# A change to a kernel

A Trainium2 kernel in raw Bass for eight cores. Each change is traced through the code before it is run; then its result is given, and at the end why.

## The inputs

From the reference program:

~~~python
kernel_name = 'mk_dlrm_tower_d1_rec_r8_1a91f6'
~~~

The reference program's inputs, by name, type and shape, before any split over the cores:

~~~text
dense_ctx: float32 [2048, 16]
ids: int32 [2048, 32]
tbl_0: float32 [1000, 256]
tbl_1: float32 [12500, 256]
tbl_2: float32 [1250, 256]
tbl_3: float32 [12500, 256]
tbl_4: float32 [1000, 256]
tbl_5: float32 [1000, 256]
tbl_6: float32 [1000, 256]
tbl_7: float32 [1000, 256]
tbl_8: float32 [12500, 256]
tbl_9: float32 [1250, 256]
tbl_10: float32 [1000, 256]
tbl_11: float32 [1250, 256]
tbl_12: float32 [1000, 256]
tbl_13: float32 [1250, 256]
tbl_14: float32 [1250, 256]
tbl_15: float32 [12500, 256]
tbl_16: float32 [1250, 256]
tbl_17: float32 [12500, 256]
tbl_18: float32 [1250, 256]
tbl_19: float32 [1250, 256]
tbl_20: float32 [12500, 256]
tbl_21: float32 [1000, 256]
tbl_22: float32 [12500, 256]
tbl_23: float32 [12500, 256]
tbl_24: float32 [1250, 256]
tbl_25: float32 [1000, 256]
tbl_26: float32 [1250, 256]
tbl_27: float32 [1250, 256]
tbl_28: float32 [1250, 256]
tbl_29: float32 [1000, 256]
tbl_30: float32 [1000, 256]
tbl_31: float32 [1000, 256]
W_top1: float32 [512, 512]
b_top1: float32 [512]
W_top2: float32 [512, 256]
b_top2: float32 [256]
W_top3: float32 [256, 1]
~~~

## The kernel

This version passes the check below.

~~~python
from contextlib import ExitStack
import concourse.bass as bass
from concourse import mybir
from concourse.alu_op_type import AluOpType as ALU
NCORES = 8
P = 128
NFIELD = 32
NDIM = 256
NCHUNK = NDIM // P
NDENSE = 16
NSLOT = P // NFIELD
NPAIR = NFIELD * (NFIELD - 1) // 2
NCLASS = 2
NROW = NFIELD // NCLASS
SKEW = NFIELD + NCLASS
RUN = SKEW // 2
NPICK = P
SIZES = (16, 16, 16, 8, 8)
PARTS = ((0, 1), (2,), (3,), (4,))
PAIR = 2 * NFIELD
UNIT = 2
SINGLES = 2
ROUND = 4
RING = 16
AHEAD = 4
LOAD_BEHIND = (0, 2, 4, 6)
NHID = (4, 512, 256)
BATCH_BEFORE_DOTS = {"pick": 2}
BATCH_AFTER_DOTS = {"turn": 0, "features": 4}
LATE_BATCH_BEFORE_DOTS = {"pick": 2, "features": 7}
LATE_BATCH_AFTER_DOTS = {"turn": 0}
PART_BEFORE_DOTS = {"score": 12}
PART_AFTER_DOTS = {"layer1a": 4, "layer1b": 6, "flip": 8, "layer2": 10, "layer3": 14}
TILED_BEFORE_DOTS = {"score": 10}
TILED_AFTER_DOTS = {"layer1a": 4, "layer1b": 4, "flip": 6, "layer2": 8, "layer3": 12}
def pair_rows():
    rows = []
    for start in range(0, (NPAIR + NDENSE) // NCLASS, NPICK):
        for a in range(NCLASS):
            for feature in range(start, start + NPICK):
                n, k = divmod(feature, RUN)
                row, field = divmod(SKEW * n + k + 1, NFIELD)
                i, j = sorted((NCLASS * row + a, field))
                rows.append(NPAIR + n if i == j else i * (NFIELD - 1) - i * (i - 1) // 2 + j - i - 1)
    return rows
def batches():
    return [(sum(SIZES[:b]), n) for b, n in enumerate(SIZES)]
def part_ranges():
    starts = [first for first, n in batches()]
    return [(starts[p[0]], sum(SIZES[b] for b in p)) for p in PARTS]
def plan(ngroup):
    sizes = [UNIT] * ((ngroup - SINGLES) // UNIT) + [1] * SINGLES
    units = [(sum(sizes[:u]), n) for u, n in enumerate(sizes)]
    rounds = [(first, ROUND) for first in range(0, ngroup - ROUND, ROUND)] + [(ngroup - ROUND, ROUND - 1), (ngroup - 1, 1)]
    ends = [first + n for first, n in batches()]
    part_ends = [first + n for first, n in part_ranges()]
    last, last_part = len(ends) - 1, len(part_ends) - 1
    def stages_at(unit, of_batch, of_late_batch, of_part, of_tiled_part):
        first, n = unit
        at = [(stage, b) for b in range(last)
              for stage, after in (of_batch if b < last - 1 else of_late_batch).items()
              if first < ends[b] + after <= first + n]
        at += [(stage, p) for p in range(last_part - 1)
               for stage, after in (of_part if len(PARTS[p]) > 1 else of_tiled_part).items()
               if first < part_ends[p] + after <= first + n]
        return at
    stages = []
    for u, unit in enumerate(units):
        stages.append(("rows", u))
        stages += stages_at(unit, BATCH_BEFORE_DOTS, LATE_BATCH_BEFORE_DOTS, PART_BEFORE_DOTS,
                            TILED_BEFORE_DOTS)
        stages += [("dots", w) for w in (u - 1, u) if w >= 0 and (sum(units[w]) in ends) == (w == u)]
        stages += stages_at(unit, BATCH_AFTER_DOTS, LATE_BATCH_AFTER_DOTS, PART_AFTER_DOTS,
                            TILED_AFTER_DOTS)
    stages.append(("finish", last_part))
    return units, rounds, stages
def dlrm_tower(nc, early, table, consts, out):
    fp32 = mybir.dt.float32
    int32 = mybir.dt.int32
    uint32 = mybir.dt.uint32
    ACT = mybir.ActivationFunctionType
    ngroup = early.shape[1] - P - 1
    units, rounds, stages = plan(ngroup)
    batch = batches()
    nbatch, nunit = len(batch), len(units)
    last = nbatch - 1
    K1, nhid1, nhid2 = NHID
    M1 = nhid1 // P
    NHALF = K1 // NCLASS
    assert NHALF == 2 and NROW == NDENSE
    part = part_ranges()
    npart = len(part)
    last_part = npart - 1
    part_of = {b: p for p, of in enumerate(PARTS) for b in of}
    samples = [n * NSLOT for first, n in part]
    tiles = [P // n for n in samples]
    outs1 = [nhid1 // t for t in tiles]
    outs2 = [nhid2 // t for t in tiles]
    assert all(n * t == P for n, t in zip(samples, tiles))
    NXP = 2
    HALF_ROWS = NROW // NHALF
    unit_of_end = {first + n: u for u, (first, n) in enumerate(units)}
    round_ending = {unit_of_end[first + n]: r for r, (first, n) in enumerate(rounds)}
    round_of = {g: r for r, (first, n) in enumerate(rounds) for g in range(first, first + n)}
    batch_of = {g: b for b, (first, n) in enumerate(batch) for g in range(first, first + n)}
    ctx = ExitStack()
    with ctx:
        def sb(name, shape, dt=fp32):
            return ctx.enter_context(nc.sbuf_tensor(name, shape, dt))
        def pb(name, shape):
            return ctx.enter_context(nc.psum_tensor(name, shape, fp32))
        def sem(name):
            return ctx.enter_context(nc.semaphore(name))
        early_sb = sb("early_sb", [P, ngroup + 1 + P], int32)
        places_sb = early_sb[:, 0:ngroup + 1]
        ident = early_sb[:, ngroup + 1:].bitcast(fp32)
        row_of = sb("row_of", [P, ngroup], int32)
        rows = sb("rows", [P, ngroup, NDIM])
        rows_t = sb("rows_t", [P, RING, NCHUNK, P])
        dots = [sb(f"dots{b}", [P, NROW, NFIELD]) for b in range(nbatch)]
        square = [sb(f"square{b}", [P, 1 + NROW * SKEW]) for b in range(nbatch)]
        feat = sb("feat", [P, nbatch, NROW * RUN])
        consts_sb = sb("consts_sb", list(consts.shape))
        ncap = 1 + nbatch * NROW
        small_sizes = sorted({n for n in samples if n < P})
        widths = [ncap, M1, nhid2, nhid2, K1 * nhid1, M1 * nhid2]
        for n in small_sizes:
            widths += [nhid1 * n // P, nhid2 * n // P, nhid2 * n // P, n]
        starts = [sum(widths[:i]) for i in range(len(widths) + 1)]
        fields = [consts_sb[:, left:right] for left, right in zip(starts, starts[1:])]
        cap_dense, bias1_t, bias2, weight3, w1_flat, w2_flat = fields[0:6]
        small_parts = {n: fields[6 + 4 * i:10 + 4 * i] for i, n in enumerate(small_sizes)}
        w1_sb = w1_flat.rearrange("p (k n) -> p k n", n=nhid1)
        w2_sb = w2_flat.rearrange("p (k n) -> p k n", n=nhid2)
        feat_t = sb("feat_t", [P, K1, ngroup * NSLOT])
        sum1 = [sb(f"sum1_{p}", [P, outs1[p]]) for p in range(npart)]
        hid1 = [sb(f"hid1_{p}", [P, outs1[p]]) for p in range(npart)]
        weighed = [sb(f"weighed{p}", [P, outs2[p]]) for p in range(npart)]
        part_score = sb("part_score", [P, npart])
        y_row = sb("y_row", [1, ngroup * NSLOT])
        xp = [pb(f"xp{i}", [P, UNIT, NCHUNK, P]) for i in range(NXP)]
        gp = [pb(f"gp{i}", [P, ROUND * P]) for i in range(2)]
        mlp = [pb(f"mlp{i}", [P, nhid1]) for i in range(4)]
        early_loaded = sem("early_loaded")
        consts_loaded = sem("consts_loaded")
        row_of_ready = sem("row_of_ready")
        gathered = [sem(f"gathered{u}") for u in range(nunit)]
        transposed = sem("transposed")
        rows_t_act = sem("rows_t_act")
        rows_t_dve = sem("rows_t_dve")
        multiplied = sem("multiplied")
        dots_act = sem("dots_act")
        dots_dve = sem("dots_dve")
        turned = sem("turned")
        feat_ready = sem("feat_ready")
        first_ready = sem("first_ready")
        feat_transposed = sem("feat_transposed")
        feat_t_ready = sem("feat_t_ready")
        layer1_done = sem("layer1_done")
        sum1_ready = sem("sum1_ready")
        flipped = sem("flipped")
        hid1_ready = sem("hid1_ready")
        layer2_done = sem("layer2_done")
        part_score_ready = sem("part_score_ready")
        layer3_done = sem("layer3_done")
        y_ready = sem("y_ready")
        y_stored = sem("y_stored")
        def features_psum(b, h):
            return (xp[0][:, 0, 0, :], mlp[3][:, 0:P])[h] if b == last else mlp[1 + 2 * h][:, 0:P]
        def layer1_psum(p):
            return gp[0][:, 0:outs1[p]] if p == last_part else mlp[0][:, 0:outs1[p]]
        def flip_psum(p):
            return xp[0][:, 0, 0, 0:outs1[p]] if p == last_part else mlp[1][:, 0:outs1[p]]
        def layer2_psum(p):
            return xp[1][:, 0, 0, 0:outs2[p]] if p == last_part else mlp[2][:, 0:outs2[p]]
        def layer3_psum(p):
            return gp[1][0:1, 0:samples[p]] if p == last_part else mlp[3][0:1, 0:samples[p]]
        def sample_range(first, n):
            return slice(first * NSLOT, (first + n) * NSLOT)
        def rows_t_taken(engine, u):
            if u % 2 == 0:
                engine.wait_ge(rows_t_act, u // 2 + 1)
            else:
                engine.wait_ge(rows_t_dve, u // 2 + 1)
        def rows_t_at(u):
            first, n = units[u]
            return rows_t[:, first % RING:first % RING + n, :, :]
        def round_dots(r, slot):
            q = slice(NFIELD * slot, NFIELD * (slot + 1))
            first, n = rounds[r]
            b = batch_of[first]
            start = first - batch[b][0]
            block = gp[r % 2][q, 0:n * P].rearrange("p (g f) -> p g f", f=P)[:, :, q]
            return dots[b][q, start:start + n, :], block
        def rounds_upto(b):
            return sum(batch_of[first] <= b for first, n in rounds)
        def y_place(p):
            return y_row[0:1, sample_range(*part[p])]
        block = ctx.enter_context(nc.Block())
        @block.sync
        def _(sp):
            sp.dma_start(early_sb[:, :], early).then_inc(early_loaded, 16)
            for i, u in enumerate(LOAD_BEHIND):
                part = slice(i * P // len(LOAD_BEHIND), (i + 1) * P // len(LOAD_BEHIND))
                sp.wait_ge(gathered[u], 16 * units[u][1])
                sp.dma_start(consts_sb[part, :], consts[part, :]).then_inc(consts_loaded, 16)
            sp.wait_ge(y_ready, npart)
            sp.dma_start(out.rearrange("b w -> w b"), y_row[:, :]).then_inc(y_stored, 16)
            sp.wait_ge(y_stored, 16)
        @block.gpsimd
        def _(pool):
            pool.wait_ge(row_of_ready, 1)
            for u, (first, n) in enumerate(units):
                if u >= AHEAD:
                    pool.wait_ge(transposed, u - AHEAD + 1)
                for g in range(first, first + n):
                    pool.indirect_dma_start(
                        out=rows[:, g, :], out_offset=None, in_=table[:, :],
                        in_offset=bass.IndirectOffsetOnAxis(ap=row_of[:, g:g + 1].bitcast(uint32), axis=0),
                    ).then_inc(gathered[u], 16)
        @block.tensor
        def _(pe):
            def transpose_rows(u):
                first, n = units[u]
                pe.wait_ge(gathered[u], 16 * n)
                if u >= NXP:
                    rows_t_taken(pe, u - NXP)
                for h in range(n):
                    for c in range(NCHUNK):
                        done = nc.tensor.transpose(xp[u % NXP][:, h, c, :], rows[:, first + h, c * P:(c + 1) * P],
                                                   ident[:, :])
                done.then_inc(transposed, 1)
            def multiply_rows(u):
                first, n = units[u]
                rows_t_taken(pe, u)
                r = round_of[first]
                start = rounds[r][0]
                if first == start and r >= 2:
                    pe.wait_ge(dots_act, r - 1)
                    pe.wait_ge(dots_dve, r - 1)
                for g in range(first, first + n):
                    step = PAIR if batch_of[g] == last else P
                    for c in range(NCHUNK):
                        for q in range(0, P, step):
                            x = rows_t[:, g % RING, c, q:q + step]
                            at = (g - start) * P + q
                            done = nc.tensor.matmul(gp[r % 2][q:q + step, at:at + step], x, x,
                                                    start=(c == 0), stop=(c == NCHUNK - 1))
                if u in round_ending:
                    done.then_inc(multiplied, 1)
            def transpose_features(b, h):
                pe.wait_ge(feat_ready, b * NHALF + h + 1)
                pe.wait_ge(first_ready, b * NHALF + h + 1)
                if h == 0 and b > 0:
                    pe.wait_ge(feat_t_ready, b * NHALF)
                if h == 0 and b < last and part_of[b] > 0:
                    pe.wait_ge(y_ready, part_of[b])
                nc.tensor.transpose(features_psum(b, h), feat[:, b, h * NPICK:(h + 1) * NPICK],
                                    ident[:, :]).then_inc(feat_transposed, 1)
            def layer1_chunk(p, k):
                if k % NCLASS == 0:
                    pe.wait_ge(feat_t_ready, PARTS[p][-1] * NHALF + k // NCLASS + 1)
                n = samples[p]
                for j in range(tiles[p]):
                    done = nc.tensor.matmul(layer1_psum(p)[j * n:(j + 1) * n, :], feat_t[:, k, sample_range(*part[p])],
                                            w1_sb[:, k, j * outs1[p]:(j + 1) * outs1[p]],
                                            start=(k == 0), stop=(k == K1 - 1))
                if k == K1 - 1:
                    done.then_inc(layer1_done, 1)
            def flip(p):
                pe.wait_ge(sum1_ready, p + 1)
                for c in range(outs1[p] // P):
                    at = slice(c * P, (c + 1) * P)
                    done = nc.tensor.transpose(flip_psum(p)[:, at], sum1[p][:, at], ident[:, :])
                done.then_inc(flipped, 1)
            def layer2_bias(p):
                n = samples[p]
                for j in range(tiles[p]):
                    q = j * n
                    nc.tensor.matmul(layer2_psum(p)[q:q + n, :], ident[:, q:q + 1].broadcast_to([P, n]),
                                     bias2 if n == P else small_parts[n][1], start=True, stop=False)
            def layer2_chunks(p, chunks):
                n = samples[p]
                if 0 in chunks:
                    pe.wait_ge(hid1_ready, p + 1)
                for k in chunks:
                    had, c = divmod(k, M1 // tiles[p])
                    for j in range(tiles[p]):
                        done = nc.tensor.matmul(layer2_psum(p)[j * n:(j + 1) * n, :],
                                                hid1[p][:, c * P + had * n:c * P + (had + 1) * n],
                                                w2_sb[:, k, j * outs2[p]:(j + 1) * outs2[p]],
                                                start=False, stop=(k == M1 - 1))
                if M1 - 1 in chunks:
                    done.then_inc(layer2_done, 1)
            def layer3(p):
                pe.wait_ge(part_score_ready, p + 1)
                n = samples[p]
                nc.tensor.matmul(layer3_psum(p), part_score[:, p:p + 1], ident[:, :] if n == P else small_parts[n][3],
                                 start=True, stop=True).then_inc(layer3_done, 1)
            def finish(p):
                before = p - 1
                for k in range(K1):
                    layer1_chunk(before, k)
                for h in range(NHALF):
                    transpose_features(last, h)
                flip(before)
                for k in range(K1):
                    layer1_chunk(p, k)
                layer2_bias(before)
                layer2_chunks(before, range(0, M1 // 2))
                flip(p)
                layer2_bias(p)
                layer2_chunks(before, range(M1 // 2, M1))
                layer2_chunks(p, range(M1))
                layer3(before)
                layer3(p)
            pe.wait_ge(early_loaded, 16)
            for stage, at in stages:
                if stage == "rows":
                    transpose_rows(at)
                elif stage == "dots":
                    multiply_rows(at)
                elif stage == "features":
                    if at == 0:
                        pe.wait_ge(consts_loaded, 16 * len(LOAD_BEHIND))
                    for h in range(NHALF):
                        transpose_features(at, h)
                elif stage == "layer1a":
                    for k in range(0, K1 // 2):
                        layer1_chunk(at, k)
                elif stage == "layer1b":
                    for k in range(K1 // 2, K1):
                        layer1_chunk(at, k)
                elif stage == "flip":
                    flip(at)
                elif stage == "layer2":
                    layer2_bias(at)
                    layer2_chunks(at, range(M1))
                elif stage == "layer3":
                    layer3(at)
                elif stage == "finish":
                    finish(at)
        @block.scalar
        def _(act):
            def take_rows_t(u):
                if u % 2 == 0:
                    n = units[u][1]
                    act.wait_ge(transposed, u + 1)
                    nc.scalar.copy(rows_t_at(u), xp[u % NXP][:, 0:n, :, :]).then_inc(rows_t_act, 1)
            def take_dots(u):
                if u in round_ending:
                    r = round_ending[u]
                    act.wait_ge(multiplied, r + 1)
                    for slot in (0, 1):
                        done = nc.scalar.copy(*round_dots(r, slot))
                    done.then_inc(dots_act, 1)
            def pick(b):
                skewed = square[b][:, 2:2 + (NROW - 1) * SKEW].rearrange("p (r s) -> p r s", s=SKEW)
                run = feat[:, b, :].rearrange("p (r k) -> p r k", k=RUN)
                for h in range(NHALF):
                    act.wait_ge(turned, b * NHALF + h + 1)
                    r = slice(h * HALF_ROWS, min((h + 1) * HALF_ROWS, NROW - 1))
                    nc.scalar.copy(run[:, r, 1:], skewed[:, r, 0:RUN - 1]).then_inc(feat_ready, 1)
            def take_flip(p):
                act.wait_ge(flipped, p + 1)
                if samples[p] == P:
                    for c in range(M1):
                        at = slice(c * P, (c + 1) * P)
                        done = nc.scalar.activation(hid1[p][:, at], flip_psum(p)[:, at], ACT.Relu,
                                                    bias=bias1_t[:, c:c + 1])
                else:
                    done = nc.scalar.activation(hid1[p][:, :], flip_psum(p), ACT.Relu)
                done.then_inc(hid1_ready, 1)
            def take_layer3(p):
                act.wait_ge(layer3_done, p + 1)
                nc.scalar.copy(y_place(p), layer3_psum(p)).then_inc(y_ready, 1)
            def finish(p):
                pick(last)
                take_flip(p - 1)
                take_flip(p)
                take_layer3(p - 1)
                take_layer3(p)
            for stage, at in stages:
                if stage == "rows":
                    take_rows_t(at)
                elif stage == "dots":
                    take_dots(at)
                elif stage == "pick":
                    pick(at)
                elif stage == "flip":
                    take_flip(at)
                elif stage == "layer3":
                    take_layer3(at)
                elif stage == "finish":
                    finish(at)
        @block.vector
        def _(dve):
            def take_rows_t(u):
                if u % 2 == 1:
                    n = units[u][1]
                    dve.wait_ge(transposed, u + 1)
                    nc.vector.tensor_copy(rows_t_at(u), xp[u % NXP][:, 0:n, :, :]).then_inc(rows_t_dve, 1)
            def take_dots(u):
                if u in round_ending:
                    r = round_ending[u]
                    dve.wait_ge(multiplied, r + 1)
                    for slot in (2, 3):
                        done = nc.vector.tensor_copy(*round_dots(r, slot))
                    done.then_inc(dots_dve, 1)
            def turn(b):
                dve.wait_ge(dots_act, rounds_upto(b))
                dve.wait_ge(dots_dve, rounds_upto(b))
                if b == 0:
                    dve.wait_ge(consts_loaded, 16 * len(LOAD_BEHIND))
                for h in range(NHALF):
                    i = slice(h * NFIELD // NHALF, (h + 1) * NFIELD // NHALF)
                    nc.vector.transpose(
                        square[b][:, i.start * NROW:i.stop * NROW].rearrange("p (i g) -> p i g", g=NROW),
                        dots[b][:, :, i].rearrange("p g i -> p i g")).then_inc(turned, 1)
                skewed = square[b][:, 1:].rearrange("p (r s) -> p r s", s=SKEW)
                run = feat[:, b, :].rearrange("p (r k) -> p r k", k=RUN)
                for h in range(NHALF):
                    dve.wait_ge(turned, b * NHALF + h + 1)
                    r = slice(h * HALF_ROWS, (h + 1) * HALF_ROWS)
                    at = 1 + b * NROW
                    nc.vector.scalar_tensor_tensor(run[:, r, 0], skewed[:, r, 0], cap_dense[:, 0:1],
                                                   cap_dense[:, at + r.start:at + r.stop],
                                                   ALU.min, ALU.add).then_inc(first_ready, 1)
            def take_features(b, h):
                n = batch[b][1]
                dve.wait_ge(feat_transposed, b * NHALF + h + 1)
                mine = feat_t[:, h * NCLASS:(h + 1) * NCLASS, sample_range(*batch[b])]
                every = features_psum(b, h).rearrange("p (s a g) -> p a s g", a=NCLASS, g=NROW)
                nc.vector.tensor_copy(mine.rearrange("p a (s g) -> p a s g", g=n),
                                      every[:, :, :, 0:n]).then_inc(feat_t_ready, 1)
            def take_layer1(p):
                dve.wait_ge(layer1_done, p + 1)
                if samples[p] == P:
                    done = nc.vector.tensor_copy(sum1[p][:, :], layer1_psum(p))
                else:
                    done = nc.vector.tensor_tensor(sum1[p][:, :], layer1_psum(p), small_parts[samples[p]][0], ALU.add)
                done.then_inc(sum1_ready, 1)
            def take_score(p):
                dve.wait_ge(layer2_done, p + 1)
                nc.vector.scalar_tensor_tensor(weighed[p][:, :], layer2_psum(p), 0.0,
                                               weight3 if samples[p] == P else small_parts[samples[p]][2],
                                               ALU.max, ALU.mult,
                                               accum_out=part_score[:, p:p + 1]).then_inc(part_score_ready, 1)
            def finish(p):
                turn(last)
                take_layer1(p - 1)
                for h in range(NHALF):
                    take_features(last, h)
                take_layer1(p)
                take_score(p - 1)
                take_score(p)
            dve.wait_ge(early_loaded, 16)
            nc.vector.tensor_tensor(row_of[:, :], places_sb[:, 0:ngroup],
                                    places_sb[:, ngroup:].broadcast_to([P, ngroup]), ALU.add).then_inc(row_of_ready, 1)
            for b, (first, n) in enumerate(batch):
                if n < NROW:
                    nc.vector.memset(dots[b][:, n:, :], 0.0)
            for stage, at in stages:
                if stage == "rows":
                    take_rows_t(at)
                elif stage == "dots":
                    take_dots(at)
                elif stage == "turn":
                    turn(at)
                elif stage == "features":
                    for h in range(NHALF):
                        take_features(at, h)
                elif stage == "layer1b":
                    take_layer1(at)
                elif stage == "score":
                    take_score(at)
                elif stage == "finish":
                    finish(at)
def kernel(**inputs):
    import numpy as np
    import concourse.bacc as bacc
    from concourse.bass_utils import run_bass_kernel_spmd
    x = {name: np.asarray(a) for name, a in inputs.items()}
    tables = [x[f"tbl_{n}"] for n in range(NFIELD)]
    samples = x["ids"].shape[0] // NCORES
    groups = batches()
    starts = np.cumsum([0] + [t.shape[0] for t in tables[:-1]]).astype(np.int32)
    def by_partition(a):
        return np.ascontiguousarray(a.reshape(-1, P, a.shape[1]).transpose(1, 0, 2))
    b1, b2, w3 = x["b_top1"], x["b_top2"], x["W_top3"]
    small = [b1.reshape(-1, P).T, np.tile(b2.reshape(1, -1), (P, 1)), np.tile(w3.reshape(1, -1), (P, 1))]
    tiled = []
    for s in sorted({n * NSLOT for first, n in part_ranges() if n * NSLOT < P}):
        tiles = P // s
        tiled += [np.repeat(a.reshape(tiles, -1), s, axis=0) for a in (b1, b2, w3)]
        tiled.append(np.tile(np.eye(s, dtype=np.float32), (tiles, 1)))
    table = np.concatenate(tables, axis=0)
    shared = [np.concatenate(small, axis=1).astype(np.float32)]
    shared += [by_partition(a).reshape(P, -1) for a in (x["W_top1"][pair_rows()], x["W_top2"])]
    eye = np.eye(P, dtype=np.float32).view(np.int32)
    in_maps = []
    for c in range(NCORES):
        ids, dense = [], np.zeros((NSLOT, NCLASS, NROW, 1 + len(groups) * NDENSE), np.float32)
        dense[:, 0, :, 0] = np.finfo(np.float32).max
        for b, (first, n) in enumerate(groups):
            own = slice(c * samples + first * NSLOT, c * samples + (first + n) * NSLOT)
            ids.append(x["ids"][own].reshape(NSLOT, n, NFIELD).transpose(0, 2, 1).reshape(P, n))
            dense[:, 1, 0:n, 1 + b * NDENSE:1 + (b + 1) * NDENSE] = x["dense_ctx"][own].reshape(NSLOT, n, NDENSE)
        places = np.concatenate(ids + [np.tile(starts, NSLOT)[:, None]], axis=1)
        in_maps.append({"early": np.concatenate([places, eye], axis=1), "table": table,
                        "consts": np.concatenate([dense.reshape(P, -1), *shared, *tiled], axis=1)})
    nc = bacc.Bacc("TRN2", target_bir_lowering=False, num_devices=NCORES)
    aps = {name: nc.dram_tensor(name, a.shape, mybir.dt.from_np(a.dtype), kind="ExternalInput").ap()
           for name, a in in_maps[0].items()}
    out = nc.dram_tensor("y", (samples, 1), mybir.dt.float32, kind="ExternalOutput").ap()
    dlrm_tower(nc, aps["early"], aps["table"], aps["consts"], out)
    r = run_bass_kernel_spmd(nc, in_maps, core_ids=list(range(NCORES)))
    return np.concatenate([r.results[c]["y"] for c in range(NCORES)], axis=0)
~~~

## The check

Each version is built for the chip and then run in the instruction-level simulator with its race detector on. The run must end, and the outputs must be finite and agree with the reference within bounds. A version can fail by a data race, a semaphore race, a deadlock, NaN or inf, wrong values, a read of memory that it has not written, or a refusal by the build. The simulator fills memory that was never written with NaN and refuses most reads of bytes that still belong to an earlier tile.

## Change 1, to the kernel above

~~~diff
--- before.py
+++ after.py
@@ -20,7 +20,7 @@
 PAIR = 2 * NFIELD
 UNIT = 2
 SINGLES = 2
-ROUND = 4
+ROUND = 8
 RING = 16
 AHEAD = 4
 LOAD_BEHIND = (0, 2, 4, 6)
@@ -51,7 +51,8 @@
 def plan(ngroup):
     sizes = [UNIT] * ((ngroup - SINGLES) // UNIT) + [1] * SINGLES
     units = [(sum(sizes[:u]), n) for u, n in enumerate(sizes)]
-    rounds = [(first, ROUND) for first in range(0, ngroup - ROUND, ROUND)] + [(ngroup - ROUND, ROUND - 1), (ngroup - 1, 1)]
+    rounds = [(first, ROUND) for first in range(0, ngroup - ROUND, ROUND)]
+    rounds += [(ngroup - 8, 4), (ngroup - 4, 3), (ngroup - 1, 1)]
     ends = [first + n for first, n in batches()]
     part_ends = [first + n for first, n in part_ranges()]
     last, last_part = len(ends) - 1, len(part_ends) - 1
@@ -140,7 +141,7 @@
         y_row = sb("y_row", [1, ngroup * NSLOT])
         xp = [pb(f"xp{i}", [P, UNIT, NCHUNK, P]) for i in range(NXP)]
         gp = [pb(f"gp{i}", [P, ROUND * P]) for i in range(2)]
-        mlp = [pb(f"mlp{i}", [P, nhid1]) for i in range(4)]
+        mlp = [pb(f"mlp{i}", [P, nhid1]) for i in range(2)]
         early_loaded = sem("early_loaded")
         consts_loaded = sem("consts_loaded")
         row_of_ready = sem("row_of_ready")
@@ -166,15 +167,15 @@
         y_ready = sem("y_ready")
         y_stored = sem("y_stored")
         def features_psum(b, h):
-            return (xp[0][:, 0, 0, :], mlp[3][:, 0:P])[h] if b == last else mlp[1 + 2 * h][:, 0:P]
+            return xp[0][:, 0, 0, :] if b == last and h == 0 else mlp[1][:, h * P:(h + 1) * P]
         def layer1_psum(p):
             return gp[0][:, 0:outs1[p]] if p == last_part else mlp[0][:, 0:outs1[p]]
         def flip_psum(p):
-            return xp[0][:, 0, 0, 0:outs1[p]] if p == last_part else mlp[1][:, 0:outs1[p]]
+            return xp[0][:, 0, 0, 0:outs1[p]] if p == last_part else mlp[0][:, 0:outs1[p]]
         def layer2_psum(p):
-            return xp[1][:, 0, 0, 0:outs2[p]] if p == last_part else mlp[2][:, 0:outs2[p]]
+            return xp[1][:, 0, 0, 0:outs2[p]] if p == last_part else mlp[1][:, NHALF * P:NHALF * P + outs2[p]]
         def layer3_psum(p):
-            return gp[1][0:1, 0:samples[p]] if p == last_part else mlp[3][0:1, 0:samples[p]]
+            return gp[1][0:1, 0:samples[p]] if p == last_part else mlp[0][0:1, 0:samples[p]]
         def sample_range(first, n):
             return slice(first * NSLOT, (first + n) * NSLOT)
         def rows_t_taken(engine, u):
@@ -253,13 +254,13 @@
                 pe.wait_ge(first_ready, b * NHALF + h + 1)
                 if h == 0 and b > 0:
                     pe.wait_ge(feat_t_ready, b * NHALF)
-                if h == 0 and b < last and part_of[b] > 0:
-                    pe.wait_ge(y_ready, part_of[b])
                 nc.tensor.transpose(features_psum(b, h), feat[:, b, h * NPICK:(h + 1) * NPICK],
                                     ident[:, :]).then_inc(feat_transposed, 1)
             def layer1_chunk(p, k):
                 if k % NCLASS == 0:
                     pe.wait_ge(feat_t_ready, PARTS[p][-1] * NHALF + k // NCLASS + 1)
+                if k == 0 and 0 < p < last_part:
+                    pe.wait_ge(y_ready, p)
                 n = samples[p]
                 for j in range(tiles[p]):
                     done = nc.tensor.matmul(layer1_psum(p)[j * n:(j + 1) * n, :], feat_t[:, k, sample_range(*part[p])],
@@ -428,7 +429,7 @@
                                                    ALU.min, ALU.add).then_inc(first_ready, 1)
             def take_features(b, h):
                 n = batch[b][1]
-                dve.wait_ge(feat_transposed, b * NHALF + h + 1)
+                dve.wait_ge(feat_transposed, b * NHALF + (h + 1 if b == last else NHALF))
                 mine = feat_t[:, h * NCLASS:(h + 1) * NCLASS, sample_range(*batch[b])]
                 every = features_psum(b, h).rearrange("p (s a g) -> p a s g", a=NCLASS, g=NROW)
                 nc.vector.tensor_copy(mine.rearrange("p a (s g) -> p a s g", g=n),
~~~

### Trace

1. The diff, hunk by hunk.
 - `ROUND` goes from 4 to 8, which also doubles each `gp`.
 - `plan` builds eight-group rounds and ends with (ngroup-8,4), (ngroup-4,3), (ngroup-1,1).
 - `mlp` shrinks from four tensors to two.
 - `features_psum`: the last batch keeps xp[0] for h=0; everything else is mlp[1] columns h*128.
 - `flip_psum` moves to mlp[0], `layer2_psum` to mlp[1] from column 256, `layer3_psum` to mlp[0].
 - `transpose_features` loses its `y_ready` wait; `layer1_chunk` gains `pe.wait_ge(y_ready, p)` at k=0 for 0<p<last_part.
 - `take_features` waits for both transposes unless b is last.

2. PSUM space. Each xp is 2*2*128*4 = 2048 bytes, one bank. Each gp is 1024*4 = 4096 bytes, two banks. Each mlp is 512*4 = 2048 bytes. The total is 2+4+2 = 8 banks, which is exactly the 16 KiB per partition that the Trainium skill's PSUM page gives. No `mlp[2]` or `mlp[3]` remains in the five psum helpers. It fits.

3. Rounds. SIZES sum to 64, so rounds 0..6 start at 0,8,...,48 with 8 groups; round 7 is (56,4), round 8 (60,3), round 9 (63,1). Batches start at 0,16,32,48,56, so no round straddles a batch. Unit ends are 2,4,...,62,63,64, and every round end (8,...,56,60,63,64) is among them, so `unit_of_end` finds each. `round_dots` for round 1 writes dots[0] groups 8:16; for round 7 dots[4] 0:4, then 4:7, then 7:8. All 64 groups are filled once.

4. Does a matmul cross a bank in the wider gp? `at=(g-start)*P+q` is at most 7*128+64, and each output is 128 or 64 columns within a 128-column block, so groups 0..3 lie in the first bank and 4..7 in the second. The c=0 `start` clears bits of the bank, but each group's c=1 follows before the next group; in the last batch the two interleaved q halves are on different quadrants. No open sum is cleared.

5. gp reuse. Round r waits `dots_act` and `dots_dve` >= r-1, which counts rounds 0..r-2; r=2 wants 1, r=9 wants 8, so round 7's readers of gp[1] are done. ACT reads slots 0,1 and DVE slots 2,3, so the two are on different quadrants. One read over two banks is legal by the advanced page of the Trainium skill.

6. The parity of the tail changed: the last round is now 9, on gp[1], and round 8 is on gp[0]. Can `layer1_psum(3)` in gp[0] or `layer3_psum(3)` in gp[1] overtake a dots copy? `layer1_chunk(3,0)` waits feat_t_ready >= 9. That comes after features of batch 4, after `pick`, after `turned`, after turn(4), which waits `rounds_upto(4)` = 10 on both dots semaphores. Layer 3 is later on PE. Closed.

7. `turn` counts: rounds_upto gives 2,4,6,7,10. At unit ends 16,32,48,56 `dots` for that unit is placed in the same unit, before turn, so the closing round is already in every engine's stream. No cyclic wait appears. The rows_t ring depends on units (16 groups, 8 units), not rounds: transpose of u is issued after the multiplies of u-8, unaffected.

8. Stage positions. Features: b=0 at 20, 1 at 36, 2 at 52, 3 at 63. Part 0: layer1a 36, layer1b 38, flip 40, layer2 42, score 44, layer3 46. Part 1: layer1 52, flip 54, layer2 56, score 58, layer3 60. Part 2 and part 3 are in `finish`.

9. mlp[0], shared by layer 1, flip and layer 3. Part 0: layer1 completes, DVE copies and raises sum1_ready to 1; flip waits sum1_ready >= 1 before writing. ACT reads the flip and raises hid1_ready; layer2 waits on it, and layer3 later waits part_score_ready >= 1. So each write follows the preceding read. Part 1's layer1 at 52 waits y_ready >= 1, raised by ACT's copy at 46. Part 2's layer1 in finish waits y_ready >= 2, raised by ACT at 60. Can that wait block forever? PE issues layer3(1) at 60, before finish, and DVE's score(1) is at 58. No. Layer1a and layer1b of part 0 straddle units 36..38, and nothing else writes mlp[0] there.

10. mlp[1], shared by features and layer 2. Could a transpose land while DVE reads the same bank? For b<4 `b*NHALF + NHALF` makes DVE wait for both transposes, 2,4,6,8; the next batch's h=0 waits feat_t_ready >= 2b. Its h=1 follows on PE, before DVE's next read. First-batch h=1 needs only pick(0) and turn(0), both earlier in their streams, so the longer wait cannot lock.

11. Does layer 2 hit DVE feature reads? Layer2(0) at 42 follows layer1 k=2, which waited feat_t_ready >= 4, both reads of batch 1. Layer2(1) at 56 follows feat_t_ready >= 6. Conversely, features(2) at 52 follow layer3(0) at 46, which waited part_score_ready >= 1, hence the score read; features(3) at 63 follow layer3(1) at 60 likewise.

12. Finish. Transposes of batch 4 go to xp[0] and mlp[1] columns 128:256 after feat_t_ready >= 8. Does `layer2_bias(2)` write the mlp[1] bank while DVE reads h=1? PE first runs `layer1_chunk(3,2)`, waiting feat_t_ready >= 10, so that read is over. Between the bias and the chunks of part 2 come flip(3) into xp[0] and layer2_bias(3) into xp[1]; no transpose clears mlp[1]'s bits. Elsewhere bias and chunks are adjacent.

13. The removed `y_ready` wait protected the old mlp[3] shared by features and layer 3; features now share no bank with layer 3. flip(2) in mlp[0] waits sum1_ready >= 3, and layer3(2) comes after hid1_ready >= 3 and part_score_ready >= 3. Columns 256+outs2 are at most 512, within the bank.

14. Forecast: no fault was found. The riskiest new access is the sharing of mlp[1] by DVE's feature and score reads with PE's writes. It is closed by the full `feat_transposed` wait, by `feat_t_ready` in `transpose_features` and in layer 1 and by `part_score_ready` in layer 3. A pass is expected.

Verdict before the run: it passes the check (chance of passing: 90 in 100).

### Result

The version passed the check. It also gave the right result on a Trainium2 chip.

## Why change 1 passed

A near version failed with a data race:

~~~text
PsumBankConflict: PSUM bank conflict (core 0): DVE READ(mlp1) and the earlier PE WRITE(mlp1) both use PSUM bank 7, partitions 0-31, and nothing orders them: the earlier instruction is PE instruction #78 and engine DVE is only synchronized with PE instructions through #77.
Prior Instruction I-402 :  PE Matmult wait:S[first_ready]>=2 out=[dt.float32@mlp1_set+128:[[512, 128], [1, 128]]] in=[dt.float32@early_sb_set+65:[[193, 128], [1, 128]], dt.float32@feat_set+128:[[1360, 128], [1, 128]]] start_tensor_calc=True stop_tensor_calc=True is_transpose=True tile_size=(128, 128) tile_position=(0, 0)  update:S[feat_transposed]++1
[cut]
~~~

From that version to this one:

~~~diff
--- before.py
+++ after.py
@@ -430,5 +430,5 @@
             def take_features(b, h):
                 n = batch[b][1]
-                dve.wait_ge(feat_transposed, b * NHALF + h + 1)
+                dve.wait_ge(feat_transposed, b * NHALF + (h + 1 if b == last else NHALF))
                 mine = feat_t[:, h * NCLASS:(h + 1) * NCLASS, sample_range(*batch[b])]
                 every = features_psum(b, h).rearrange("p (s a g) -> p a s g", a=NCLASS, g=NROW)
~~~

The version holds although `features_psum` now puts both halves of every batch but the last into one tensor: `mlp[1][:, h * P:(h + 1) * P]`. Before the change the halves lay in `mlp[1]` and `mlp[3]`, so DVE could copy half 0 while PE wrote half 1; the separate tensors were the protection.

The near version kept `dve.wait_ge(feat_transposed, b * NHALF + h + 1)`. For batch 0, half 0, that is a wait for 1, which PE #77 meets. PE #78, I-402, waits on `first_ready` >= 2 and writes `mlp1` at +128: half 1, different columns but bank 7, partitions 0-31. The message says nothing orders it against the DVE read. The part shown does not print the DVE instruction, but it is batch 0's half-0 copy: that copy's wait for 1 ends at #77, while the half-1 copy waits for 2, which covers #78.

This version waits for `b * NHALF + (h + 1 if b == last else NHALF)`, which is 2 for batch 0, so both writes precede the first read. The next batch's half 0 waits `feat_t_ready`. The last batch may keep `h + 1`, because its half 0 is in `xp[0]`.

The deciding rule is per bank and quadrant, not per address: the message applies it, and the Trainium skill's PSUM page states it for the chip. The near version on a chip: not run.

The trace in hindsight. The forecast was right, and step 10 decided it: DVE waits for 2, 4, 6 and 8, so both transposes precede its first read.

Step 12 is false in its order: "Between the bias and the chunks of part 2 come flip(3)". `finish` runs `layer2_chunks(before, range(0, M1 // 2))`, chunks 0 and 1, directly after part 2's bias; flip(3) and part 3's bias fall between chunks 1 and 2. Also false there: "Elsewhere bias and chunks are adjacent". Part 3's bias is followed by part 2's chunks 2 and 3. Neither changes the conclusion, as those writes go to `xp[0]`, `xp[1]` and `mlp[1]`.

The result settles the space total of eight banks and that the longer wait does not deadlock.

To carry over. When a change packs two PSUM tiles that were in separate tensors into one bank and the same quadrants, check that every reader of the first tile on another engine than the writer of the second is ordered before or after that writer by a wait, even where their columns are disjoint.
